# A change to a kernel

A Trainium2 kernel in raw Bass for eight cores. Each change is traced through the code before it is run; then its result is given, and at the end why.

## The inputs

From the reference program:

~~~python
kernel_name = 'mk_seq_preln_d1_jaxref_1024_f81518'
def setup_inputs(seed: int = 0):
    np.random.seed(seed)
    _w = jnp.asarray
    def _L0_attn_setup():
        import jax, jax.numpy as jnp
        import numpy as np
        EPS = 1e-08
        key = jax.random.key(seed)
        k0, k1, k2, k3 = jax.random.split(key, 4)
        B, S, D = (8, 2048, 1024)
        scale = 1.0 / np.sqrt(D)
        x = jax.random.normal(k0, (B, S, D), dtype=jnp.float32)
        Wq = jax.random.normal(k1, (D, D), dtype=jnp.float32) * scale
        Wk = jax.random.normal(k2, (D, D), dtype=jnp.float32) * scale
        Wv = jax.random.normal(k3, (D, D), dtype=jnp.float32) * scale
        return {'x': x, 'Wq': Wq, 'Wk': Wk, 'Wv': Wv}
    _L0_attn_in = _L0_attn_setup()
    def _L0_ffn_setup():
        import jax, jax.numpy as jnp
        import numpy as np
        BLOCK = 16
        _GRID = jnp.array([0.0, 0.5, 1.0, 1.5, 2.0, 3.0, 4.0, 6.0], dtype=jnp.float32)
        _MID = jnp.array([0.25, 0.75, 1.25, 1.75, 2.5, 3.5, 5.0], dtype=jnp.float32)
        def fp4_quant_dequant(x):
            shape = x.shape
            xb = x.reshape(shape[:-1] + (shape[-1] // BLOCK, BLOCK))
            scale = jnp.max(jnp.abs(xb), axis=-1, keepdims=True) / 6.0
            scale = jnp.maximum(scale, jnp.float32(1e-12))
            xn = xb / scale
            idx = jnp.searchsorted(_MID, jnp.abs(xn))
            q = _GRID[idx] * jnp.sign(xn) * scale
            return q.reshape(shape)
        def fp4_linear(x, w):
            xq = fp4_quant_dequant(x)
            wq = fp4_quant_dequant(w)
            return jnp.einsum('bsk,nk->bsn', xq, wq)
        key = jax.random.key(seed)
        k1, k2, k3, k4 = jax.random.split(key, 4)
        H, I = (1024, 2816)
        x = jax.random.normal(k1, (4, 4096, H), dtype=jnp.float32)
        w_gate = jax.random.normal(k2, (I, H), dtype=jnp.float32) * 0.02
        w_up = jax.random.normal(k3, (I, H), dtype=jnp.float32) * 0.02
        w_down = jax.random.normal(k4, (H, I), dtype=jnp.float32) * 0.02
        return {'x': x, 'w_gate': w_gate, 'w_up': w_up, 'w_down': w_down}
    _L0_ffn_in = _L0_ffn_setup()
    _d = {
        "L0_attn_x": _L0_attn_in["x"],
        "L0_attn_Wq": _L0_attn_in["Wq"],
        "L0_attn_Wk": _L0_attn_in["Wk"],
        "L0_attn_Wv": _L0_attn_in["Wv"],
        "L0_ffn_w_gate": _L0_ffn_in["w_gate"],
        "L0_ffn_w_up": _L0_ffn_in["w_up"],
        "L0_ffn_w_down": _L0_ffn_in["w_down"],
    }
    _x0 = _d["L0_attn_x"]
    _d["L0_attn_x"] = jax.random.normal(jax.random.fold_in(jax.random.key(seed), 1), (32, 2048, 1024), dtype=_x0.dtype)
    del _x0
    return _d
~~~

## The kernel

This version passes the check below. Parts that the changes do not touch are left out, as marked.

~~~python
import numpy as np
import ml_dtypes
import contextlib
import concourse.bass as bass
import concourse.mybir as mybir
from concourse.bass_utils import run_bass_kernel_spmd
dt = mybir.dt
F32, F16, I16 = dt.float32, dt.float16, dt.int16
ALU = mybir.AluOpType
ACT = mybir.ActivationFunctionType
AX = mybir.AxisListType
D = 1024
DFF = 2816
NCORES = 8
_c = np.float64(np.pi) / 512.0
PI_HI = float(np.float32(_c))
PI_LO = float(np.float32(_c - np.float64(np.float32(_c))))
SIXTH = 1.0 / 6.0
V_TH = [(0.25, 0.5), (0.75, 0.5)]
S_TH = [1.25, 1.75, 2.5, 3.5, 5.0]
SCALE_UP = 16384.0
ACT_CONSTS = [1e-5, 1e-8, -1.0, -0.5, -1.25, -1.75, -2.5, -3.5, -5.0]
_CONST_CACHE = {}
def host_consts():
# ... lines 25 to 30 left out
    ms = ((-ef + 512) % 1024) - 512
    mc[mc == -512] = 0
    ms[ms == -512] = 0
    MF = np.concatenate([mc, ms[:, 1:512]], axis=1).astype(np.int16)
    MA = np.ascontiguousarray(MF.T)
    aw = np.full(1024, 2.0 / 1024.0, dtype=np.float32)
    aw[0] = 1.0 / 1024.0
    aw[512] = 1.0 / 1024.0
    AW = np.ascontiguousarray(aw.reshape(8, 128).T)
    t = np.arange(128)
    U = (t[:, None] <= t[None, :]).astype(np.float16)
    ONESROW = np.ones((1, 128), dtype=np.float16)
    IDENT = np.eye(128, dtype=np.float16)
    _CONST_CACHE.update(MF=MF, MA=MA, AW=AW, U=U, ONESROW=ONESROW, IDENT=IDENT)
    return _CONST_CACHE
def build(nb, seq):
    NT = nb * (seq // 128)
    NCH = seq // 128
    rows = nb * seq
    nc = bass.Bass("TRN2", target_bir_lowering=False)
    h_x = nc.dram_tensor("x", [rows, D], F32, kind="ExternalInput").ap()
    h_wq = nc.dram_tensor("wq", [D, D], F32, kind="ExternalInput").ap()
    h_wk = nc.dram_tensor("wk", [D, D], F32, kind="ExternalInput").ap()
    h_wv = nc.dram_tensor("wv", [D, D], F32, kind="ExternalInput").ap()
    h_wg = nc.dram_tensor("wg", [DFF, D], F32, kind="ExternalInput").ap()
    h_wu = nc.dram_tensor("wu", [DFF, D], F32, kind="ExternalInput").ap()
    h_wd = nc.dram_tensor("wd", [D, DFF], F32, kind="ExternalInput").ap()
    h_mf = nc.dram_tensor("mf", [D, D], I16, kind="ExternalInput").ap()
    h_ma = nc.dram_tensor("ma", [D, D], I16, kind="ExternalInput").ap()
    h_aw = nc.dram_tensor("aw", [128, 8], F32, kind="ExternalInput").ap()
    h_u = nc.dram_tensor("u", [128, 128], F16, kind="ExternalInput").ap()
    h_ones = nc.dram_tensor("onesrow", [1, 128], F16, kind="ExternalInput").ap()
    h_id = nc.dram_tensor("ident", [128, 128], F16, kind="ExternalInput").ap()
    h_out = nc.dram_tensor("out", [rows, D], F32, kind="ExternalOutput").ap()
    h_x2 = nc.dram_tensor("x2spill", [rows, D], F32, kind="Internal").ap()
    h_wgq = nc.dram_tensor("wgq", [DFF, D], F16, kind="Internal").ap()
    h_wuq = nc.dram_tensor("wuq", [DFF, D], F16, kind="Internal").ap()
    h_wdq = nc.dram_tensor("wdq", [D, DFF], F16, kind="Internal").ap()
    es = contextlib.ExitStack()
    SB = lambda n, s, d=F32: es.enter_context(nc.sbuf_tensor(n, s, d))
    SEM = lambda n: es.enter_context(nc.semaphore(n))
    cpool = SB("cpool", [128, len(ACT_CONSTS)])
    for i, v in enumerate(ACT_CONSTS):
        nc.const_aps.register(F32, v, cpool[:, i:i + 1])
    u16 = SB("u16", [128, 128], F16)
    ones16 = SB("ones16", [1, 128], F16)
    onescol = SB("onescol", [128, 1], F16)
    id16 = SB("id16", [128, 128], F16)
    aw_sb = SB("aw_sb", [128, 8])
    mhalf = SB("mhalf", [128, 1])
    x2_sb = [SB(f"x2_{r}", [128, D]) for r in range(2)]
    PSA = [es.enter_context(nc.psum_tensor(f"psa{i}", [128, D], F32))
           for i in range(3)]
    PSD = es.enter_context(nc.psum_tensor("psd", [128, D], F32))
    PST = PSD[:, 0:512].bitcast(F16)
    PSC = PSD[:, 512:1024]
    scopeA = es.enter_context(contextlib.ExitStack())
    SA = lambda n, s, d=F32: scopeA.enter_context(nc.sbuf_tensor(n, s, d))
    G16 = {k: SA(f"g16_{k}", [128, 8 * D], F16) for k in "qkv"}
    A16 = SA("a16", [128, 8 * D], F16)
    x_sb = [SA(f"x_{r}", [128, D]) for r in range(2)]
    xln = [SA(f"xln_{r}", [128, D], F16) for r in range(2)]
    xlnT = [SA(f"xlnT_{r}", [128, D], F16) for r in range(2)]
    fqh = [SA(f"fqh_{r}", [128, D], F16) for r in range(2)]
    fk16 = SA("fk16", [128, D], F16)
    fq16 = SA("fq16", [128, D], F16)
    fkh = [SA(f"fkh_{r}", [128, D], F16) for r in range(2)]
    fv_s = [SA(f"fv_{r}", [128, D], F16) for r in range(2)]
    z_s = [SA(f"z_{r}", [128, D], F16) for r in range(2)]
    w_s = [SA(f"w_{r}", [128, D], F16) for r in range(2)]
    wT = [SA(f"wT_{r}", [128, D], F16) for r in range(2)]
    zt = [[SA(f"zt_{r}_{i}", [128, 511], F16) for i in range(3)] for r in range(2)]
    wt = [[SA(f"wt_{r}_{i}", [128, 511], F16) for i in range(3)] for r in range(2)]
    uu2 = [SA(f"uu_{r}", [128, D]) for r in range(2)]
    nn = {k: [SA(f"nn_{k}{r}", [128, 513], F16) for r in range(2)] for k in "qk"}
    stats = [SA(f"stats_{r}", [128, 12]) for r in range(2)]
    mv = [SA(f"mv_{r}", [128, 2]) for r in range(2)]
    vtmp = [SA(f"vtmp_{r}", [128, 1]) for r in range(2)]
    rln = [SA(f"rln_{r}", [128, 1]) for r in range(2)]
    chi = SA("chi", [1, nb * D], F16)
    clo = SA("clo", [1, nb * D], F16)
    with contextlib.ExitStack() as scopeP:
        SP = lambda n, s, d=F32: scopeP.enter_context(nc.sbuf_tensor(n, s, d))
        F16b = SP("f16b", [128, 8 * D], F16)
        W16 = SP("w16b", [128, 8 * D], F16)
        wraw = SP("wraw_0", [128, D])
        angb = SP("angb", [128, D])
        mfs = [SP(f"mfs_{r}", [128, D], I16) for r in range(2)]
    qraw = [SA(f"qraw_{i}", [128, D]) for i in range(2)]
    qbm = SA("qbm", [128, 64])
    qinv = SA("qinv", [128, 64])
    qsd = SA("qsd", [128, 64])
    q16b = SA("q16b", [128, D], F16)
    lbq = [SA(f"lbq_{i}", [128, D], F16) for i in range(5)]
    scopeA.close()
    wjobs = []
    for h_w, h_q, nrow in ((h_wg, h_wgq, 22), (h_wu, h_wuq, 22)):
        for i in range(nrow):
            wjobs.append((h_w, h_q, i, 0, D))
    for i in range(8):
        for cc_ in range(3):
            off = cc_ * D
            wjobs.append((h_wd, h_wdq, i, off, min(D, DFF - off)))
    NW = len(wjobs)
    s_const, s_ld, s_ang, s_sin, s_asc = map(SEM, ("const", "ld", "ang", "sin", "asc"))
    s_mf = [SEM("mf0"), SEM("mf1")]
    s_wraw, s_w16, s_gpe, s_g = map(SEM, ("wraw", "w16", "gpe", "g"))
    s_x = [SEM("xld0"), SEM("xld1")]
    s_bn, s_rs, s_xln, s_xadd = map(SEM, ("bn", "rs", "xln", "xadd"))
    s_tr, s_xlnT, s_kv, s_q = map(SEM, ("tr", "xlnT", "kv", "q"))
    s_fk, s_fv, s_fq = map(SEM, ("fk", "fv", "fq"))
    s_n = {"k": SEM("nk"), "q": SEM("nq")}
    s_u = {"k": SEM("uk"), "q": SEM("uq")}
    s_fh = {"k": SEM("fkh"), "q": SEM("fqh")}
    s_z, s_cum, s_psc, s_chi, s_clo = map(SEM, ("z", "cum", "psc", "chi", "clo"))
    s_w, s_wtr, s_wT, s_ir, s_x2 = map(SEM, ("w", "wtr", "wT", "ir", "x2"))
    s_x2st = [SEM("x2st0"), SEM("x2st1")]
    s_qld = [SEM("qld0"), SEM("qld1")]
    s_qs, s_lad, s_sign, s_qst = map(SEM, ("qs", "lad", "sign", "qst"))
    NL = 17
    def ladder(v, which, wid, nb16, src3, s_lad_, base, inv, sd, out3, bufs, s_sg, sg_val):
        ah, b1, b2, b3, b4 = bufs
        bc = lambda a: a.unsqueeze(2).broadcast_to((128, nb16, 16))
        a3 = lambda tens: tens[:, 0:wid].rearrange("p (b k) -> p b k", k=16)
        a2 = lambda tens: tens[:, 0:wid]
        if which in (0, 1):
            v.tensor_tensor(a3(ah), src3, bc(inv), ALU.mult).then_inc(s_lad_, 1)
            v.wait_ge(s_lad_, base + 1)
            v.scalar_tensor_tensor(a2(ah), a2(ah), -1.0, a2(ah), ALU.mult,
                                   ALU.max).then_inc(s_lad_, 1)
        if which in (0, 2):
            v.wait_ge(s_lad_, base + 2)
            v.tensor_scalar(a2(b3), a2(ah), 1.25, 0.5, ALU.is_gt, ALU.mult).then_inc(s_lad_, 1)
            v.tensor_scalar(a2(b4), a2(ah), 1.75, 0.5, ALU.is_gt, ALU.mult).then_inc(s_lad_, 1)
            v.wait_ge(s_lad_, base + 4)
            v.tensor_tensor(a2(b3), a2(b3), a2(b4), ALU.add).then_inc(s_lad_, 1)
            v.tensor_scalar(a2(b1), a2(ah), 0.25, 0.5, ALU.is_gt, ALU.mult).then_inc(s_lad_, 1)
            v.tensor_scalar(a2(b2), a2(ah), 0.75, 0.5, ALU.is_gt, ALU.mult).then_inc(s_lad_, 1)
            v.wait_ge(s_lad_, base + 7)
            v.tensor_tensor(a2(b1), a2(b1), a2(b2), ALU.add).then_inc(s_lad_, 1)
            v.wait_ge(s_lad_, base + 8)
            v.tensor_scalar(a2(b2), a2(ah), 2.5, 1.0, ALU.is_gt, ALU.mult).then_inc(s_lad_, 1)
            v.tensor_scalar(a2(b4), a2(ah), 3.5, 1.0, ALU.is_gt, ALU.mult).then_inc(s_lad_, 1)
            v.wait_ge(s_lad_, base + 10)
            v.tensor_tensor(a2(b2), a2(b2), a2(b4), ALU.add).then_inc(s_lad_, 1)
            v.wait_ge(s_lad_, base + 11)
            v.tensor_scalar(a2(b4), a2(ah), 5.0, 2.0, ALU.is_gt, ALU.mult).then_inc(s_lad_, 1)
            v.wait_ge(s_lad_, base + 12)
            v.tensor_tensor(a2(b2), a2(b2), a2(b4), ALU.add).then_inc(s_lad_, 1)
            v.wait_ge(s_lad_, base + 13)
            v.tensor_tensor(a2(b1), a2(b1), a2(b2), ALU.add).then_inc(s_lad_, 1)
            v.wait_ge(s_lad_, base + 14)
            v.tensor_tensor(a2(b1), a2(b1), a2(b3), ALU.add).then_inc(s_lad_, 1)
        if which in (0, 3):
            v.wait_ge(s_sg, sg_val)
            v.tensor_tensor(a3(b2), a3(b2), bc(sd), ALU.mult).then_inc(s_lad_, 1)
            v.wait_ge(s_lad_, base + 16)
            v.tensor_tensor(out3, a3(b1), a3(b2), ALU.mult).then_inc(s_lad_, 1)
    def b3d(ap):
        return ap.rearrange("p (b k) -> p b k", k=16)
    scopeB = es.enter_context(contextlib.ExitStack())
    SB2 = lambda n, s, d=F32: scopeB.enter_context(nc.sbuf_tensor(n, s, d))
    WgT = SB2("wgT", [128, 8 * DFF], F16)
    WuT = SB2("wuT", [128, 8 * DFF], F16)
    WdT = SB2("wdT", [128, 22 * D], F16)
    NX = 4
    xr = [SB2(f"xr_{i}", [128, D]) for i in range(NX)]
    st2 = [SB2(f"st2_{r}", [128, 12]) for r in range(2)]
    mv2 = [SB2(f"mv2_{r}", [128, 2]) for r in range(2)]
    ve2 = [SB2(f"ve2_{r}", [128, 1]) for r in range(2)]
    rs2 = [SB2(f"rs2_{r}", [128, 1]) for r in range(2)]
    nm2 = [SB2(f"nm2_{r}", [128, 1]) for r in range(2)]
    xf = SB2("xf", [128, D])
    xbm = SB2("xbm", [128, 64])
    xsd = SB2("xsd", [128, 64])
    xiv = SB2("xiv", [128, 64])
    xn = SB2("xn", [128, D], F16)
    xq = [SB2(f"xq_{r}", [128, D], F16) for r in range(2)]
    xqT = [SB2(f"xqT_{r}", [128, 8, 128], F16) for r in range(2)]
    sil = [SB2(f"sil_{i}", [128, 512]) for i in range(3)]
    hf = [SB2(f"hf_{m}", [128, 1024]) for m in range(3)]
    hbm = SB2("hbm", [128, 64])
    hsd = SB2("hsd", [128, 64])
    hiv = SB2("hiv", [128, 64])
    hn = SB2("hn", [128, 1024], F16)
    hq = [SB2(f"hq_{m}", [128, 1024], F16) for m in range(2)]
    hqT = [SB2(f"hqT_{r}", [128, 22, 128], F16) for r in range(2)]
    JCH = [(o, min(512, DFF - o)) for o in range(0, DFF, 512)]
    SEC = [(0, 1024), (1024, 1024), (2048, 768)]
    NJ = len(JCH)
    s_wl = SEM("wl")
    s_xr = [SEM(f"xr{i}") for i in range(NX)]
    s_bn2, s_rs2, s_xf = map(SEM, ("bn2", "rs2", "xf"))
    s_xqz = SEM("xqz")
    s_xqT = [SEM(f"xqT{r}") for r in range(2)]
    s_hqT = [[SEM(f"hqT{r}{m}") for m in range(3)] for r in range(2)]
    s_gu, s_sil, s_h, s_hqz = map(SEM, ("gu", "sil", "h", "hqz"))
    s_dn, s_res = map(SEM, ("dn", "res"))
    s_out = [SEM(f"out{i}") for i in range(NX)]
    def trow(t):
        return (t % nb) * seq + (t // nb) * 128
    def ffn_sync(sp):
        n = 0
        for kk in range(8):
            for dst, h_q in ((WgT, h_wgq), (WuT, h_wuq)):
                sp.dma_start(dst[:, kk * DFF:(kk + 1) * DFF],
                             h_q[0:DFF, kk * 128:(kk + 1) * 128],
                             transpose=True).then_inc(s_wl, 16)
        for gk in range(22):
            sp.dma_start(WdT[:, gk * D:(gk + 1) * D],
                         h_wdq[0:D, gk * 128:(gk + 1) * 128],
                         transpose=True).then_inc(s_wl, 16)
        def xload(t):
            if t >= NX:
                sp.wait_ge(s_out[t % NX], 16 * (t // NX))
            sp.dma_start(xr[t % NX][:], h_x2[trow(t):trow(t) + 128, :]).then_inc(s_xr[t % NX], 16)
        def xT(t):
            sp.wait_ge(s_xqz, 7 * t + 7)
            if t >= 2:
                sp.wait_ge(s_gu, NJ * (t - 1))
            sp.dma_start_transpose(xqT[t % 2][:], xq[t % 2][:]).then_inc(s_xqT[t % 2], 16)
        def hT(t, m):
            o, w = SEC[m]
            sp.wait_ge(s_hqz, 7 * (3 * t + m) + 7)
            if t >= 2:
                sp.wait_ge(s_dn, t - 1)
            sp.dma_start_transpose(hqT[t % 2][:, o // 128:(o + w) // 128, :],
                                   hq[(3 * t + m) % 2][:, 0:w]).then_inc(s_hqT[t % 2][m], 16)
        for t in range(min(NX - 1, NT)):
            xload(t)
        xT(0)
        for t in range(NT):
            if t + 1 < NT:
                xT(t + 1)
            hT(t, 0)
            hT(t, 1)
            hT(t, 2)
            if t + NX - 1 < NT:
                xload(t + NX - 1)
        for i in range(NX):
            n = len(range(i, NT, NX))
            if n:
                sp.wait_ge(s_out[i], 16 * n)
    def ffn_gpsimd(g):
        def stats(t):
            r = t % 2
            g.wait_ge(s_bn2, 3 * t + 3)
            if t >= 2:
                g.wait_ge(s_xf, t - 1)
            g.tensor_scalar(ve2[r][:], mv2[r][:, 1:2], 1e-5, None, ALU.add).then_inc(s_rs2, 1)
            g.wait_ge(s_rs2, 3 * t + 1)
            g.tensor_tensor(rs2[r][:], ve2[r][:], mhalf[:], ALU.pow).then_inc(s_rs2, 1)
            g.wait_ge(s_rs2, 3 * t + 2)
            g.tensor_scalar(nm2[r][:], mv2[r][:, 0:1], rs2[r][:], -1.0, ALU.mult,
                            ALU.mult).then_inc(s_rs2, 1)
        def store(t):
            g.wait_ge(s_res, t + 1)
            g.dma_start(h_out[trow(t):trow(t) + 128, :], xr[t % NX][:]).then_inc(s_out[t % NX], 16)
        stats(0)
        for t in range(NT):
            if t + 1 < NT:
                stats(t + 1)
            if t >= 1:
                store(t - 1)
        store(NT - 1)
    def ffn_scalar(s):
        def xnorm(t):
            s.wait_ge(s_rs2, 3 * t + 3)
            if t >= 1:
                s.wait_ge(s_xqz, 7 * (t - 1) + 4)
            s.activation(xf[:], xr[t % NX][:], ACT.Identity, bias=nm2[t % 2][:],
                         scale=rs2[t % 2][:]).then_inc(s_xf, 1)
        def silu(t, j):
            o, w = JCH[j]
            n = NJ * t + j
            s.wait_ge(s_gu, n + 1)
            if n >= 3:
                s.wait_ge(s_h, n - 2)
            s.activation(sil[n % 3][:, 0:w], PSA[n % 3][:, 0:w], ACT.Silu).then_inc(s_sil, 1)
        xnorm(0)
        for t in range(NT):
            silu(t, 0)
            if t + 1 < NT:
                xnorm(t + 1)
            for j in range(1, NJ):
                silu(t, j)
    def ffn_vector(v):
        def b3(ap):
            return ap.rearrange("p (b k) -> p b k", k=16)
        def bc(ap, n):
            return ap.unsqueeze(2).broadcast_to((128, n, 16))
        def xstats(t):
            r = t % 2
            v.wait_ge(s_xr[t % NX], 16 * (t // NX + 1))
            if t >= 2:
                v.wait_ge(s_rs2, 3 * (t - 1))
            v.bn_stats(st2[r][:, 0:6], xr[t % NX][:, 0:512]).then_inc(s_bn2, 1)
            v.bn_stats(st2[r][:, 6:12], xr[t % NX][:, 512:1024]).then_inc(s_bn2, 1)
            v.wait_ge(s_bn2, 3 * t + 2)
            v.bn_aggr(mv2[r][:], st2[r][:]).then_inc(s_bn2, 1)
        def quant_a(src, bm, sd, iv, dst, w, sem, base):
            nbk = w // 16
            v.tensor_reduce(bm[:, 0:nbk], b3(src), AX.X, ALU.max,
                            apply_absolute_value=True).then_inc(sem, 1)
            v.wait_ge(sem, base + 1)
            v.tensor_scalar(sd[:, 0:nbk], bm[:, 0:nbk], SCALE_UP / 6.0, SCALE_UP * 1e-12,
                            ALU.mult, ALU.max).then_inc(sem, 1)
            v.wait_ge(sem, base + 2)
            v.reciprocal(iv[:, 0:nbk], sd[:, 0:nbk]).then_inc(sem, 1)
            v.wait_ge(sem, base + 3)
            v.tensor_tensor(b3(dst), b3(src), bc(iv[:, 0:nbk], nbk), ALU.mult).then_inc(sem, 1)
        def quant_b(n16, sd, dst, w, sem, base):
            nbk = w // 16
            bits = n16.bitcast(I16)
            v.wait_ge(sem, base + 4)
            v.tensor_scalar(bits, bits, 255.0, None, ALU.add).then_inc(sem, 1)
            v.wait_ge(sem, base + 5)
            v.tensor_scalar(bits, bits, -512, None, ALU.bitwise_and).then_inc(sem, 1)
            v.wait_ge(sem, base + 6)
            v.tensor_tensor(b3(dst), b3(n16), bc(sd[:, 0:nbk], nbk), ALU.mult).then_inc(sem, 1)
        def xquant_a(t):
            v.wait_ge(s_xf, t + 1)
            if t >= 1:
                v.wait_ge(s_xqz, 7 * t)
            quant_a(xf[:], xbm, xsd, xiv, xn[:], D, s_xqz, 7 * t)
        def xquant_b(t):
            if t >= 2:
                v.wait_ge(s_xqT[t % 2], 16 * (t // 2))
            quant_b(xn[:], xsd, xq[t % 2][:], D, s_xqz, 7 * t)
        def hmul(t, j):
            o, w = JCH[j]
            n = NJ * t + j
            m = j // 2
            v.wait_ge(s_sil, n + 1)
            if t >= 1:
                v.wait_ge(s_hqz, 7 * (3 * (t - 1) + m) + 4)
            v.tensor_tensor(hf[m][:, o - 1024 * m:o - 1024 * m + w], sil[n % 3][:, 0:w],
                            PSA[n % 3][:, 512:512 + w], ALU.mult).then_inc(s_h, 1)
        def hquant(t, m):
            o, w = SEC[m]
            n = 3 * t + m
            v.wait_ge(s_h, NJ * t + 2 * m + 2)
            if n >= 1:
                v.wait_ge(s_hqz, 7 * n)
            quant_a(hf[m][:, 0:w], hbm, hsd, hiv, hn[:, 0:w], w, s_hqz, 7 * n)
            if n >= 2:
                t2, m2 = divmod(n - 2, 3)
                v.wait_ge(s_hqT[t2 % 2][m2], 16 * (t2 // 2 + 1))
            quant_b(hn[:, 0:w], hsd, hq[n % 2][:, 0:w], w, s_hqz, 7 * n)
        def tail(t):
            v.wait_ge(s_dn, t + 1)
            v.tensor_tensor(xr[t % NX][:], xr[t % NX][:], PSD[:], ALU.add).then_inc(s_res, 1)
        xstats(0)
        xquant_a(0)
        xquant_b(0)
        for t in range(NT):
            nxt = t + 1 < NT
            if nxt:
                xstats(t + 1)
            hmul(t, 0)
            if nxt:
                xquant_a(t + 1)
            hmul(t, 1)
            if nxt:
                xquant_b(t + 1)
            hmul(t, 2)
            hquant(t, 0)
            hmul(t, 3)
            hmul(t, 4)
            hquant(t, 1)
            hmul(t, 5)
            hquant(t, 2)
            if t >= 1:
                tail(t - 1)
        tail(NT - 1)
    def ffn_tensor(pe):
        def gu(t, j):
            o, w = JCH[j]
            n = NJ * t + j
            r = t % 2
            if j == 0:
                pe.wait_ge(s_xqT[r], 16 * (t // 2 + 1))
            if n >= 3:
                pe.wait_ge(s_h, n - 2)
            for kk in range(8):
                pe.matmul(PSA[n % 3][:, 0:w], xqT[r][:, kk, :],
                          WgT[:, kk * DFF + o: kk * DFF + o + w],
                          start=(kk == 0), stop=(kk == 7))
                mm = pe.matmul(PSA[n % 3][:, 512:512 + w], xqT[r][:, kk, :],
                               WuT[:, kk * DFF + o: kk * DFF + o + w],
                               start=(kk == 0), stop=(kk == 7))
            mm.then_inc(s_gu, 1)
        def down(t):
            r = t % 2
            for m in range(3):
                pe.wait_ge(s_hqT[r][m], 16 * (t // 2 + 1))
            if t >= 1:
                pe.wait_ge(s_res, t)
            for gk in range(22):
                for hh in range(2):
                    mm = pe.matmul(PSD[:, hh * 512:(hh + 1) * 512], hqT[r][:, gk, :],
                                   WdT[:, gk * D + hh * 512: gk * D + (hh + 1) * 512],
                                   start=(gk == 0), stop=(gk == 21))
            mm.then_inc(s_dn, 1)
        pe.wait_ge(s_wl, 16 * 38)
        for t in range(NT):
            for j in range(NJ):
                gu(t, j)
            if t >= 1:
                down(t - 1)
        down(NT - 1)
    block = es.enter_context(nc.Block())
    def sync(sp):
        for t in range(NT):
            b, c = t % nb, t // nb
            r = t % 2
            row0 = b * seq + c * 128
            if t >= 2:
                sp.wait_ge(s_x2, t - 1)
            sp.dma_start(x_sb[r][:], h_x[row0:row0 + 128, :]).then_inc(s_x[r], 16)
        sp.wait_ge(s_lad, NL * NW)
        sp.wait_ge(s_qst, 16 * NW)
        sp.wait_ge(s_x2, NT)
        sp.wait_ge(s_ir, NT)
        for r in range(2):
            sp.wait_ge(s_x2st[r], 16 * (NT // 2))
        ffn_sync(sp)
    def gpsimd(g):
        for i, cv in enumerate(ACT_CONSTS):
            g.memset(cpool[:, i:i + 1], cv).then_inc(s_const, 1)
        g.memset(mhalf[:], -0.5).then_inc(s_const, 1)
        g.memset(onescol[:], 1.0).then_inc(s_const, 1)
        def a_stats(t):
            r = t % 2
            g.wait_ge(s_bn, 3 * t + 3)
            if t >= 2:
                g.wait_ge(s_xln, t - 1)
            g.tensor_scalar(vtmp[r][:], mv[r][:, 1:2], 1e-5, None, ALU.add).then_inc(s_rs, 1)
            g.wait_ge(s_rs, 2 * t + 1)
            g.tensor_tensor(rln[r][:], vtmp[r][:], mhalf[:], ALU.pow).then_inc(s_rs, 1)
            g.wait_ge(s_xln, t + 1)
            g.tensor_tensor(x_sb[r][:], x_sb[r][:], xln[r][:], ALU.add).then_inc(s_xadd, 1)
        g.wait_ge(s_const, len(ACT_CONSTS) + 2)
        a_stats(0)
        for t in range(NT):
            b, c = t % nb, t // nb
            r = t % 2
            row0 = b * seq + c * 128
            if t + 1 < NT:
                a_stats(t + 1)
            g.wait_ge(s_x2, t + 1)
            g.dma_start(h_x2[row0:row0 + 128, :], x2_sb[r][:]).then_inc(s_x2st[r], 16)
        ffn_gpsimd(g)
    def scalar(s):
        s.dma_start(u16[:], h_u).then_inc(s_ld, 16)
        s.dma_start(ones16[:], h_ones).then_inc(s_ld, 16)
        s.dma_start(id16[:], h_id).then_inc(s_ld, 16)
        s.dma_start(aw_sb[:], h_aw).then_inc(s_ld, 16)
        s.wait_ge(s_const, len(ACT_CONSTS) + 2)
        for ec in range(8):
            r = ec % 2
            if ec >= 2:
                s.wait_ge(s_ang, 2 * (ec - 1))
            s.dma_start(mfs[r][:], h_mf[ec * 128:(ec + 1) * 128, :]).then_inc(s_mf[r], 16)
            s.wait_ge(s_ang, 2 * ec + 2)
            s.activation(F16b[:, ec * D:(ec + 1) * D], angb[:], ACT.Sin).then_inc(s_sin, 1)
        for ki, h_w in enumerate((h_wq, h_wk, h_wv)):
# ... lines 498 to 508 left out
        def evac_fkfv(t):
            r = t % 2
            s.wait_ge(s_kv, t + 1)
            if t >= 1:
                s.wait_ge(s_fh["k"], 2 * t)
            s.copy(fk16[:], PSA[0][:]).then_inc(s_fk, 1)
            if t >= 2:
                s.wait_ge(s_z, 6 * (t - 1))
            s.copy(fv_s[r][:], PSA[1][:]).then_inc(s_fv, 1)
        def norm(t, kn, srct):
            r = t % 2
# ... lines 520 to 533 left out
        def q_load(wi):
            h_w, h_q, i, coff, wid = wjobs[wi]
            if wi >= 2:
                s.wait_ge(s_lad, NL * (wi - 2) + 2)
                s.wait_ge(s_sign, wi - 1)
            s.dma_start(qraw[wi % 2][:, 0:wid],
                        h_w[i * 128:(i + 1) * 128, coff:coff + wid]).then_inc(s_qld[wi % 2], 16)
        def q_sign(wi):
            h_w, h_q, i, coff, wid = wjobs[wi]
            s.wait_ge(s_lad, NL * wi + 15)
            s.activation(lbq[2][:, 0:wid], qraw[wi % 2][:, 0:wid], ACT.Sign).then_inc(s_sign, 1)
        def q_store(wi):
            h_w, h_q, i, coff, wid = wjobs[wi]
            s.wait_ge(s_lad, NL * wi + 17)
            s.dma_start(h_q[i * 128:(i + 1) * 128, coff:coff + wid],
                        q16b[:, 0:wid]).then_inc(s_qst, 16)
# ... lines 550 to 552 left out
        for t in range(NT):
# ... lines 554 to 561 left out
            if t >= 1:
                s.wait_ge(s_fh["q"], 2 * t)
            s.copy(fq16[:], PSA[0][:]).then_inc(s_fq, 1)
            s.wait_ge(s_fq, t + 1)
            s.wait_ge(s_n["k"], 6 * t + 6)
# ... lines 567 to 569 left out
            if c < NCH - 1:
                for hh in range(2):
                    s.wait_ge(s_psc, 2 * t + hh + 1)
                    s.wait_ge(s_cum, t + 1)
                    if t >= 1:
                        s.wait_ge(s_clo, 2 * t + hh)
                    s.copy(chi[0:1, bs + hh * 512: bs + (hh + 1) * 512],
                           PSC[0:1, 0:512]).then_inc(s_chi, 1)
            s.wait_ge(s_wtr, t + 1)
            if t >= 2:
                s.wait_ge(s_ir, t - 1)
            s.copy(wT[r][:], PST).then_inc(s_wT, 1)
            if t + 1 < NT:
                evac_fkfv(t + 1)
# ... lines 584 to 591 left out
    def vector(v):
        def angle(i):
            r = i % 2
            v.wait_ge(s_mf[r], 16 * (i // 2 + 1))
            if i >= 1:
                v.wait_ge(s_sin, i)
            v.tensor_scalar(angb[:], mfs[r][:], PI_HI, None, ALU.mult).then_inc(s_ang, 1)
            v.wait_ge(s_ang, 2 * i + 1)
            v.scalar_tensor_tensor(angb[:], mfs[r][:], PI_LO, angb[:], ALU.mult,
                                   ALU.add).then_inc(s_ang, 1)
        for ec in range(8):
            angle(ec)
        for ki, kn in enumerate("qkv"):
# ... lines 605 to 610 left out
            for dc in range(8):
                v.wait_ge(s_gpe, 8 * ki + dc + 1)
                v.tensor_copy(G16[kn][:, dc * D:(dc + 1) * D], PSA[0][:]).then_inc(s_g, 1)
        v.wait_ge(s_ld, 64)
        for rc in range(8):
# ... lines 616 to 634 left out
        def ln_tr(t):
            r = t % 2
            v.wait_ge(s_tr, t + 1)
            if t >= 2:
                v.wait_ge(s_q, t - 1)
            v.tensor_copy(xlnT[r][:], PST).then_inc(s_xlnT, 1)
        def usum(t, kn):
            r = t % 2
            uux = uu2[r]
            v.wait_ge(s_n[kn], 6 * t + 2)
            v.tensor_tensor(uux[:, 1:512], uux[:, 1:512], uux[:, 513:1024],
                            ALU.add).then_inc(s_u[kn], 1)
        def unit(t, kn, srct, dst):
            r = t % 2
            v.wait_ge(s_n[kn], 6 * t + 6)
            if kn == "q" and t >= 2:
                v.wait_ge(s_w, 6 * (t - 1))
            if kn == "k" and t >= 2:
                v.wait_ge(s_z, 6 * (t - 1))
            v.tensor_tensor(dst[r][:, 0:513], srct[:, 0:513], nn[kn][r][:],
                            ALU.mult).then_inc(s_fh[kn], 1)
            v.tensor_tensor(dst[r][:, 513:1024], srct[:, 513:1024], nn[kn][r][:, 1:512],
                            ALU.mult).then_inc(s_fh[kn], 1)
# ... lines 658 to 679 left out
        def q_lad(wi, which):
            h_w, h_q, i, coff, wid = wjobs[wi]
            nb16 = wid // 16
            if which == 3 and wi >= 1:
                v.wait_ge(s_qst, 16 * wi)
            ladder(v, which, wid, nb16, b3d(qraw[wi % 2][:, 0:wid]), s_lad, NL * wi,
                   qinv[:, 0:nb16], qsd[:, 0:nb16], b3d(q16b[:, 0:wid]), lbq,
                   s_sign, wi + 1)
# ... lines 688 to 693 left out
        for t in range(NT):
# ... lines 695 to 734 left out
            if t >= 2:
                v.wait_ge(s_wtr, t - 1)
            v.tensor_tensor(w_[:, 0:513], PSA[2][:, 0:513], q_[:, 0:513],
                            ALU.mult).then_inc(s_w, 1)
            v.tensor_tensor(wtr[0][:], PSA[2][:, 513:1024], q_[:, 513:1024],
                            ALU.mult).then_inc(s_w, 1)
            v.wait_ge(s_w, 6 * t + 2)
            v.tensor_tensor(w_[:, 1:512], w_[:, 1:512], wtr[0][:], ALU.add).then_inc(s_w, 1)
            v.tensor_tensor(wtr[1][:], PSA[2][:, 513:1024], q_[:, 1:512],
                            ALU.mult).then_inc(s_w, 1)
            v.tensor_tensor(wtr[2][:], PSA[2][:, 1:512], q_[:, 513:1024],
                            ALU.mult).then_inc(s_w, 1)
            v.wait_ge(s_w, 6 * t + 5)
# ... lines 748 to 753 left out
            if t >= 2:
                v.wait_ge(s_x2st[r], 16 * (t // 2))
            v.tensor_tensor(x2_sb[r][:], x_sb[r][:], PSA[2][:], ALU.add).then_inc(s_x2, 1)
            if t < NW:
                q_lad(t, 3)
# ... lines 759 to 763 left out
    def tensor(pe):
        for ki, kn in enumerate("qkv"):
            for dc in range(8):
                if ki + dc > 0:
                    pe.wait_ge(s_g, 8 * ki + dc)
                for ec in range(8):
# ... lines 770 to 773 left out
                    for hh in range(2):
                        mm = pe.matmul(
                            PSA[0][:, hh * 512:(hh + 1) * 512],
                            W16[:, ec * D + dc * 128: ec * D + (dc + 1) * 128],
                            F16b[:, ec * D + hh * 512: ec * D + (hh + 1) * 512],
                            start=(ec == 0), stop=(ec == 7))
                mm.then_inc(s_gpe, 1)
        def ln_tr(t):
            r = t % 2
            pe.wait_ge(s_xln, t + 1)
            if t >= 1:
                pe.wait_ge(s_xlnT, t)
            if t >= 2:
                pe.wait_ge(s_wT, t - 1)
            for j in range(8):
                mm = pe.transpose(PST[:, j * 128:(j + 1) * 128],
                                  xln[r][:, j * 128:(j + 1) * 128], id16[:])
            mm.then_inc(s_tr, 1)
        def projkv(t):
            r = t % 2
            pe.wait_ge(s_xlnT, t + 1)
            if t >= 1:
                pe.wait_ge(s_fq, t)
                pe.wait_ge(s_fv, t)
            for kk in range(8):
                for kn, psi in (("k", 0), ("v", 1)):
                    for hh in range(2):
                        mm = pe.matmul(
                            PSA[psi][:, hh * 512:(hh + 1) * 512],
                            xlnT[r][:, kk * 128:(kk + 1) * 128],
                            G16[kn][:, kk * D + hh * 512: kk * D + (hh + 1) * 512],
                            start=(kk == 0), stop=(kk == 7))
            mm.then_inc(s_kv, 1)
        pe.wait_ge(s_ld, 64)
        pe.wait_ge(s_const, len(ACT_CONSTS) + 2)
# ... lines 809 to 812 left out
        for t in range(NT):
# ... lines 814 to 816 left out
            pe.wait_ge(s_fk, t + 1)
            for kk in range(8):
                for hh in range(2):
                    mm = pe.matmul(
                        PSA[0][:, hh * 512:(hh + 1) * 512],
                        xlnT[r][:, kk * 128:(kk + 1) * 128],
                        G16["q"][:, kk * D + hh * 512: kk * D + (hh + 1) * 512],
                        start=(kk == 0), stop=(kk == 7))
            mm.then_inc(s_q, 1)
            if t + 1 < NT:
                ln_tr(t + 1)
# ... lines 828 to 833 left out
            for hh in range(2):
                pe.wait_ge(s_z, 6 * t + (6 if hh else 3))
                mm = pe.matmul(PSA[2][:, hh * 512:(hh + 1) * 512], u16[:],
                               z_s[r][:, hh * 512:(hh + 1) * 512],
                               start=True, stop=(c == 0))
                if c > 0:
                    pe.matmul(PSA[2][:, hh * 512:(hh + 1) * 512], ones16[:],
                              chi[0:1, bs + hh * 512: bs + (hh + 1) * 512],
                              start=False, stop=False)
                    mm = pe.matmul(PSA[2][:, hh * 512:(hh + 1) * 512], ones16[:],
                                   clo[0:1, bs + hh * 512: bs + (hh + 1) * 512],
                                   start=False, stop=True)
            mm.then_inc(s_cum, 1)
            if c < NCH - 1:
                for hh in range(2):
                    if 2 * t + hh > 0:
                        pe.wait_ge(s_clo, 2 * t + hh)
                    mm = pe.matmul(PSC[0:1, 0:512], onescol[:],
                                   z_s[r][:, hh * 512:(hh + 1) * 512],
                                   start=True, stop=(c == 0))
                    if c > 0:
                        pe.matmul(PSC[0:1, 0:512], ones16[0:1, 0:1],
                                  chi[0:1, bs + hh * 512: bs + (hh + 1) * 512],
                                  start=False, stop=False)
                        mm = pe.matmul(PSC[0:1, 0:512], ones16[0:1, 0:1],
                                       clo[0:1, bs + hh * 512: bs + (hh + 1) * 512],
                                       start=False, stop=True)
                    mm.then_inc(s_psc, 1)
            pe.wait_ge(s_w, 6 * t + 6)
            if t + 1 < NT:
# ... lines 864 to 866 left out
            for j in range(8):
                mm = pe.transpose(PST[:, j * 128:(j + 1) * 128],
                                  w_s[r][:, j * 128:(j + 1) * 128], id16[:])
            mm.then_inc(s_wtr, 1)
            pe.wait_ge(s_wT, t + 1)
            for kk in range(8):
                for hh in range(2):
                    mm = pe.matmul(PSA[2][:, hh * 512:(hh + 1) * 512],
                                   wT[r][:, kk * 128:(kk + 1) * 128],
                                   A16[:, kk * D + hh * 512: kk * D + (hh + 1) * 512],
                                   start=(kk == 0), stop=(kk == 7))
            mm.then_inc(s_ir, 1)
        pe.wait_ge(s_x2, NT)
        ffn_tensor(pe)
# ... lines 881 to 887 left out
def kernel(L0_attn_x, L0_attn_Wq, L0_attn_Wk, L0_attn_Wv,
           L0_ffn_w_gate, L0_ffn_w_up, L0_ffn_w_down):
    x = np.ascontiguousarray(np.asarray(L0_attn_x, dtype=np.float32))
    B, S, _ = x.shape
# ... lines 892 to 915 left out
~~~

## The check

Each version is built for the chip and then run in the instruction-level simulator with its race detector on. The run must end, and the outputs must be finite and agree with the reference within bounds. A version can fail by a data race, a semaphore race, a deadlock, NaN or inf, wrong values, a read of memory that it has not written, or a refusal by the build. The simulator fills memory that was never written with NaN and refuses most reads of bytes that still belong to an earlier tile.

## Change 1, to the kernel above

~~~diff
--- before.py
+++ after.py
@@ -84,6 +84,7 @@
     PSD = es.enter_context(nc.psum_tensor("psd", [128, D], F32))
     PST = PSD[:, 0:512].bitcast(F16)
     PSC = PSD[:, 512:1024]
+    PTR = [PSA[2][:, 0:512].bitcast(F16), PSA[2][:, 512:1024].bitcast(F16)]
     scopeA = es.enter_context(contextlib.ExitStack())
     SA = lambda n, s, d=F32: scopeA.enter_context(nc.sbuf_tensor(n, s, d))
     G16 = {k: SA(f"g16_{k}", [128, 8 * D], F16) for k in "qkv"}
@@ -207,7 +208,7 @@
     xn = SB2("xn", [128, D], F16)
     xq = [SB2(f"xq_{r}", [128, D], F16) for r in range(2)]
     xqT = [SB2(f"xqT_{r}", [128, 8, 128], F16) for r in range(2)]
-    sil = [SB2(f"sil_{i}", [128, 512]) for i in range(3)]
+    sil = [SB2(f"sil_{i}", [128, 512]) for i in range(2)]
     hf = [SB2(f"hf_{m}", [128, 1024]) for m in range(3)]
     hbm = SB2("hbm", [128, 64])
     hsd = SB2("hsd", [128, 64])
@@ -222,8 +223,7 @@
     s_xr = [SEM(f"xr{i}") for i in range(NX)]
     s_bn2, s_rs2, s_xf = map(SEM, ("bn2", "rs2", "xf"))
     s_xqz = SEM("xqz")
-    s_xqT = [SEM(f"xqT{r}") for r in range(2)]
-    s_hqT = [[SEM(f"hqT{r}{m}") for m in range(3)] for r in range(2)]
+    s_xtr, s_xqT, s_htr, s_hqT = map(SEM, ("xtr", "xqT", "htr", "hqT"))
     s_gu, s_sil, s_h, s_hqz = map(SEM, ("gu", "sil", "h", "hqz"))
     s_dn, s_res = map(SEM, ("dn", "res"))
     s_out = [SEM(f"out{i}") for i in range(NX)]
@@ -244,29 +244,10 @@
             if t >= NX:
                 sp.wait_ge(s_out[t % NX], 16 * (t // NX))
             sp.dma_start(xr[t % NX][:], h_x2[trow(t):trow(t) + 128, :]).then_inc(s_xr[t % NX], 16)
-        def xT(t):
-            sp.wait_ge(s_xqz, 7 * t + 7)
-            if t >= 2:
-                sp.wait_ge(s_gu, NJ * (t - 1))
-            sp.dma_start_transpose(xqT[t % 2][:], xq[t % 2][:]).then_inc(s_xqT[t % 2], 16)
-        def hT(t, m):
-            o, w = SEC[m]
-            sp.wait_ge(s_hqz, 7 * (3 * t + m) + 7)
-            if t >= 2:
-                sp.wait_ge(s_dn, t - 1)
-            sp.dma_start_transpose(hqT[t % 2][:, o // 128:(o + w) // 128, :],
-                                   hq[(3 * t + m) % 2][:, 0:w]).then_inc(s_hqT[t % 2][m], 16)
         for t in range(min(NX - 1, NT)):
             xload(t)
-        xT(0)
-        for t in range(NT):
-            if t + 1 < NT:
-                xT(t + 1)
-            hT(t, 0)
-            hT(t, 1)
-            hT(t, 2)
-            if t + NX - 1 < NT:
-                xload(t + NX - 1)
+        for t in range(NX - 1, NT):
+            xload(t)
         for i in range(NX):
             n = len(range(i, NT, NX))
             if n:
@@ -304,16 +285,35 @@
             o, w = JCH[j]
             n = NJ * t + j
             s.wait_ge(s_gu, n + 1)
-            if n >= 3:
-                s.wait_ge(s_h, n - 2)
-            s.activation(sil[n % 3][:, 0:w], PSA[n % 3][:, 0:w], ACT.Silu).then_inc(s_sil, 1)
+            if n >= 2:
+                s.wait_ge(s_h, n - 1)
+            s.activation(sil[n % 2][:, 0:w], PSA[n % 2][:, 0:w], ACT.Silu).then_inc(s_sil, 1)
+        def xT(t):
+            s.wait_ge(s_xtr, t + 1)
+            if t >= 2:
+                s.wait_ge(s_gu, NJ * (t - 1))
+            s.copy(xqT[t % 2][:].rearrange("p a b -> p (a b)"), PTR[1]).then_inc(s_xqT, 1)
+        def hT(t, m):
+            o, w = SEC[m]
+            s.wait_ge(s_htr, 3 * t + m + 1)
+            if t >= 2:
+                s.wait_ge(s_dn, t - 1)
+            s.copy(hqT[t % 2][:, o // 128:(o + w) // 128, :].rearrange("p a b -> p (a b)"),
+                   PTR[0][:, 0:w]).then_inc(s_hqT, 1)
         xnorm(0)
+        xT(0)
         for t in range(NT):
             silu(t, 0)
             if t + 1 < NT:
                 xnorm(t + 1)
             for j in range(1, NJ):
                 silu(t, j)
+                if t >= 1 and 2 <= j < 5:
+                    hT(t - 1, j - 2)
+            if t + 1 < NT:
+                xT(t + 1)
+        for m in range(3):
+            hT(NT - 1, m)
     def ffn_vector(v):
         def b3(ap):
             return ap.rearrange("p (b k) -> p b k", k=16)
@@ -355,7 +355,7 @@
             quant_a(xf[:], xbm, xsd, xiv, xn[:], D, s_xqz, 7 * t)
         def xquant_b(t):
             if t >= 2:
-                v.wait_ge(s_xqT[t % 2], 16 * (t // 2))
+                v.wait_ge(s_xtr, t - 1)
             quant_b(xn[:], xsd, xq[t % 2][:], D, s_xqz, 7 * t)
         def hmul(t, j):
             o, w = JCH[j]
@@ -364,8 +364,8 @@
             v.wait_ge(s_sil, n + 1)
             if t >= 1:
                 v.wait_ge(s_hqz, 7 * (3 * (t - 1) + m) + 4)
-            v.tensor_tensor(hf[m][:, o - 1024 * m:o - 1024 * m + w], sil[n % 3][:, 0:w],
-                            PSA[n % 3][:, 512:512 + w], ALU.mult).then_inc(s_h, 1)
+            v.tensor_tensor(hf[m][:, o - 1024 * m:o - 1024 * m + w], sil[n % 2][:, 0:w],
+                            PSA[n % 2][:, 512:512 + w], ALU.mult).then_inc(s_h, 1)
         def hquant(t, m):
             o, w = SEC[m]
             n = 3 * t + m
@@ -374,8 +374,7 @@
                 v.wait_ge(s_hqz, 7 * n)
             quant_a(hf[m][:, 0:w], hbm, hsd, hiv, hn[:, 0:w], w, s_hqz, 7 * n)
             if n >= 2:
-                t2, m2 = divmod(n - 2, 3)
-                v.wait_ge(s_hqT[t2 % 2][m2], 16 * (t2 // 2 + 1))
+                v.wait_ge(s_htr, n - 1)
             quant_b(hn[:, 0:w], hsd, hq[n % 2][:, 0:w], w, s_hqz, 7 * n)
         def tail(t):
             v.wait_ge(s_dn, t + 1)
@@ -409,21 +408,20 @@
             n = NJ * t + j
             r = t % 2
             if j == 0:
-                pe.wait_ge(s_xqT[r], 16 * (t // 2 + 1))
-            if n >= 3:
-                pe.wait_ge(s_h, n - 2)
+                pe.wait_ge(s_xqT, t + 1)
+            if n >= 2:
+                pe.wait_ge(s_h, n - 1)
             for kk in range(8):
-                pe.matmul(PSA[n % 3][:, 0:w], xqT[r][:, kk, :],
+                pe.matmul(PSA[n % 2][:, 0:w], xqT[r][:, kk, :],
                           WgT[:, kk * DFF + o: kk * DFF + o + w],
                           start=(kk == 0), stop=(kk == 7))
-                mm = pe.matmul(PSA[n % 3][:, 512:512 + w], xqT[r][:, kk, :],
+                mm = pe.matmul(PSA[n % 2][:, 512:512 + w], xqT[r][:, kk, :],
                                WuT[:, kk * DFF + o: kk * DFF + o + w],
                                start=(kk == 0), stop=(kk == 7))
             mm.then_inc(s_gu, 1)
         def down(t):
             r = t % 2
-            for m in range(3):
-                pe.wait_ge(s_hqT[r][m], 16 * (t // 2 + 1))
+            pe.wait_ge(s_hqT, 3 * t + 3)
             if t >= 1:
                 pe.wait_ge(s_res, t)
             for gk in range(22):
@@ -432,12 +430,37 @@
                                    WdT[:, gk * D + hh * 512: gk * D + (hh + 1) * 512],
                                    start=(gk == 0), stop=(gk == 21))
             mm.then_inc(s_dn, 1)
+        def xtr(t):
+            pe.wait_ge(s_xqz, 7 * t + 7)
+            if t >= 1:
+                pe.wait_ge(s_xqT, t)
+            for kk in range(8):
+                mm = pe.transpose(PTR[1][:, kk * 128:(kk + 1) * 128],
+                                  xq[t % 2][:, kk * 128:(kk + 1) * 128], id16[:])
+            mm.then_inc(s_xtr, 1)
+        def htr(t, m):
+            o, w = SEC[m]
+            n = 3 * t + m
+            pe.wait_ge(s_hqz, 7 * n + 7)
+            if n >= 1:
+                pe.wait_ge(s_hqT, n)
+            for kk in range(w // 128):
+                mm = pe.transpose(PTR[0][:, kk * 128:(kk + 1) * 128],
+                                  hq[n % 2][:, kk * 128:(kk + 1) * 128], id16[:])
+            mm.then_inc(s_htr, 1)
         pe.wait_ge(s_wl, 16 * 38)
+        xtr(0)
         for t in range(NT):
             for j in range(NJ):
                 gu(t, j)
+                if t >= 1 and 2 <= j < 5:
+                    htr(t - 1, j - 2)
+            if t + 1 < NT:
+                xtr(t + 1)
             if t >= 1:
                 down(t - 1)
+        for m in range(3):
+            htr(NT - 1, m)
         down(NT - 1)
     block = es.enter_context(nc.Block())
     def sync(sp):
~~~

### Trace

1. The diff, hunk by hunk.
 - `PTR`: two F16 views of `PSA[2]`, one per half (2 KiB each, 1024 F16 columns).
 - `sil`: three buffers become two.
 - Semaphores: the lists `s_xqT[r]` and `s_hqT[r][m]` become single `s_xqT`, `s_hqT`; `s_xtr`, `s_htr` are new.
 - `ffn_sync`: `xT`, `hT` DMA transposes removed; the remaining `xload` calls run in one loop.
 - `ffn_scalar`: `silu` uses index `n % 2`; new copies `xT`, `hT` from `PTR` into `xqT`, `hqT`.
 - `ffn_vector`: `xquant_b` waits on `s_xtr`, `hmul` uses `n % 2`, `hquant` waits on `s_htr`.
 - `ffn_tensor`: `gu` uses `PSA[n % 2]`, `down` waits on `s_hqT`; new `xtr`, `htr` transposes, placed between the `gu` calls.

2. Is `PTR` legal and free? `PSA[2][:, 0:512]` is 512 fp32 columns, one 2 KiB bank, and `PTR[1]` is the next bank. The F16 bitcast has the same form as `PST`. Each `pe.transpose` reads an F16 [128,128] tile against `id16` and writes 128 F16 columns at an even start. The Trainium skill's PSUM page says that a 2-byte transpose writes pairs into aligned words and clears the bank's bits without accumulating; with unit step and even runs each element lands at its own address. `id16` is taken with `SB` before `scopeA`, so closing `scopeA` does not release it, and `pe.wait_ge(s_ld, 64)` covers its load. Earlier users of `PSA[2]` end with the `x2_sb` add, and PE passes `pe.wait_ge(s_x2, NT)` before `ffn_tensor`. Nothing wrong here.

3. Can `xqT` or `PTR[1]` be overwritten early? `xtr(0)` waits `s_xqz >= 7`, the last multiply of `quant_b`. `xT(0)` waits `s_xtr >= 1`, and `gu(0,0)` waits `s_xqT >= 1`. `xtr(1)` waits `s_xqz >= 14` and `s_xqT >= 1`, so the copy out of `PTR[1]` is complete before the bank is rewritten. `xT(2)` waits `s_gu >= 6`, all six `gu` of tile 0, before writing `xqT[0]`. On Vector, `xquant_b(2)` waits `s_xtr >= 1` before writing `xq[0]`. Each of these semaphores is incremented only by compute instructions of one engine, so the merged counts are unambiguous. The x path closes.

4. Does two-deep `PSA`/`sil` hold? `gu` with n = 2 waits `s_h >= 1`, so `hmul` 0 has read `PSA[0]`, and that `hmul` itself waited for `s_sil >= 1`, so the silu read is over too. `silu` with n = 2 waits `s_h >= 1` before rewriting `sil[0]`. For n = 8, `gu(1,2)` waits `s_h >= 7`: the six of tile 0 plus `hmul(1,0)`. The data are protected, but this is a tighter tie from PE to Vector than the old `n - 2` with three buffers, and it matters next.

5. Who may rewrite `hq`, and when? `hquant(t, m)` with n = 3t+m has two `hq` buffers and
`if n >= 2: v.wait_ge(s_htr, n - 1)`.
For tile 0: n = 0 and n = 1 do not wait. `hquant(0,2)`, n = 2, writes `hq[0]` and waits `s_htr >= 1`, the increment of `htr(0,0)`. Formerly the DMA queue on the sync engine performed this transpose with no `gu` call in front of it. Where is `htr(0,0)` now?

6. PE order, unrolled: `xtr(0)`; `gu(0,0)` to `gu(0,5)`; for t = 0 the test `t >= 1` fails, so no `htr`; `xtr(1)`; then t = 1: `gu(1,0)`, `gu(1,1)`, `gu(1,2)`, and only after that `htr(0,0)`, since `2 <= j < 5` first holds at j = 2 and the call follows `gu(t, j)`. After it come `gu(1,3)`, `htr(0,1)`, and so on. The waits on the engine's stream are met in program order, so `htr(0,0)` cannot start while `gu(1,2)` is blocked at its wait.

7. Vector order for t = 0: `xstats(1)`, `hmul(0,0)`, `xquant_a(1)`, `hmul(0,1)`, `xquant_b(1)`, `hmul(0,2)`, `hquant(0,0)`, `hmul(0,3)`, `hmul(0,4)`, `hquant(0,1)`, `hmul(0,5)`, `hquant(0,2)`. Then t = 1: `xstats(2)`, `hmul(1,0)`.
So `s_h` reaches 6 at `hmul(0,5)`, and its seventh increment comes only after `hquant(0,2)` has passed its wait.

8. Walk the values at the seam.
 - PE: `gu(1,0)`, n = 6, waits `s_h >= 5`: met. `gu(1,1)`, n = 7, waits `s_h >= 6`: met after `hmul(0,5)`. `gu(1,2)`, n = 8, waits `s_h >= 7`.
 - Vector: `hquant(0,2)` completes `quant_a` and then waits `s_htr >= 1`, with `s_htr` at 0.
 - `s_h` = 7 needs `hmul(1,0)`, which stands behind `hquant(0,2)`.
 - `s_htr` = 1 needs `htr(0,0)`, which stands behind `gu(1,2)`.
 The two engines wait on each other. Is there another incrementer? `s_htr` is incremented only in `htr`, and `s_h` only in `hmul`. Neither wait can be met.

9. Does the cycle depend on the tile count? It needs t = 1 to exist, so NT >= 2. `NT = nb * (seq // 128)`; with seq 2048 there are 16 chunks per batch, and a 32-batch input over eight cores gives nb = 4, hence NT = 64. The exact call is in the omitted host part, but the printed input sizes put NT far above 1.

10. Does anything else stop the run earlier? Scalar's sequence is `xnorm(0)`, `xT(0)`, `silu(0,0)`, `xnorm(1)`, `silu(0,1..5)`, `xT(1)`, `silu(1,0)`; all of these waits are served by the values above. `xnorm(2)` waits `s_rs2 >= 9`, which needs `xstats(2)`, also behind `hquant(0,2)`, so Scalar stalls as well. Sync's `xload(3)` has no `s_out` wait, and `xload(4)` waits `s_out[0] >= 16`, which never comes after the stall. The copies in `xT` flatten a contiguous 8 x 128 tile to 1024 F16 columns, matching `PTR[1]`; `hT` flattens 8 or 6 blocks to 1024 or 768, matching `w`. Scalar may read PSUM at any dtype that is element-aligned. Space shrinks by one `sil` buffer.

11. Weighing. The PSUM views, the x path and the two-deep buffers are ordered by explicit waits, and no race appears in the part that runs. The h path has a closed cycle, met on every schedule: `hquant(0,2)` needs `htr(0,0)`, that stands after `gu(1,2)`, that needs `hmul(1,0)`, and that stands after `hquant(0,2)`. The forecast is a hang in the FFN phase at the seam between tile 0 and tile 1.

Verdict before the run: it deadlocks (chance of passing: 3 in 100).

### Result

The version deadlocked.

~~~text
DeadlockException: Deadlock detected!
simulate(): machine quiescent with 5 timeline(s) still parked — deadlock:
  Core 0: DVE waits for PE, PE waits for DVE.
  Core 0: DVE is stuck at I-13862 (EventSemaphore, just before kernel.py:346): htr (Sem159) is 0 and must be >= 1. PE I-27105 (Matmult, kernel.py:448) would add 1, but comes 25 instructions after I-27080, where PE is stuck; 191 more instructions would add to it.
  Core 0: PE is stuck at I-27080 (EventSemaphore, just before kernel.py:415): h (Sem163) is 6 and must be >= 7. DVE I-13877 (TensorTensor, kernel.py:367) would add 1, but comes 15 instructions after I-13862, where DVE is stuck; 377 more instructions would add to it.
  Core 0: PL is stuck at I-944 (EventSemaphore, just before kernel.py:261): bn2 (Sem153) is 6 and must be >= 9. DVE I-13871 (BNStats, kernel.py:327) would add 1, but comes 9 instructions after I-13862, where DVE is stuck; 185 more instructions would add to it.
  Core 0: ACT is stuck at I-4959 (EventSemaphore, just before kernel.py:282): rs2 (Sem154) is 6 and must be >= 9. PL I-946 (TensorScalarPtr, kernel.py:261) would add 1, but comes 2 instructions after I-944, where PL is stuck; 185 more instructions would add to it.
  Core 0: SP is stuck at I-220 (EventSemaphore, just before kernel.py:246): out0 (Sem167) is 0 and must be >= 16. PL I-952 (DMACopy, kernel.py:269) would add 16, but comes 8 instructions after I-944, where PL is stuck; 15 more instructions would add to it.
~~~

## Trying a fix

Step 8 found this fault: DVE is stuck in `hquant(0,2)` with `htr` 0 below 1, PE in `gu(1,2)` with `h` 6 below 7. PL, ACT and SP stall behind them. A repair must issue `htr(t-1,0)` before `gu(t,2)`, with the matching `hT` copies moved alike.

~~~diff
--- before.py
+++ after.py
@@ -309,6 +309,6 @@
             for j in range(1, NJ):
                 silu(t, j)
-                if t >= 1 and 2 <= j < 5:
-                    hT(t - 1, j - 2)
+                if t >= 1 and 1 <= j < 4:
+                    hT(t - 1, j - 1)
             if t + 1 < NT:
                 xT(t + 1)
@@ -454,6 +454,6 @@
             for j in range(NJ):
                 gu(t, j)
-                if t >= 1 and 2 <= j < 5:
-                    htr(t - 1, j - 2)
+                if t >= 1 and 1 <= j < 4:
+                    htr(t - 1, j - 1)
             if t + 1 < NT:
                 xtr(t + 1)
~~~

`gu(1,1)` needs only `h` 6, so `htr(0,0)` runs and frees `hquant(0,2)`, then `hmul(1,0)` and `gu(1,2)`. `htr(0,1)` needs `hT(0,0)`, which follows `silu(1,1)`; `htr(0,2)` follows `gu(1,3)`, before `hquant(1,1)` needs it. The same order serves every later tile and the last one. No count or space changes. The remaining risk is a fault in PSUM or aliasing that the hang hid, and it looks small. Chance of passing: 90 in 100.

The patched version passed the check.

The run confirms that with `htr` and `hT` one `gu` earlier the two streams finish with right values; it is not run on a chip. The patch cures the fault and gives up one `gu` of distance before each `htr` inside the loop. "A repair must issue `htr(t-1,0)` before `gu(t,2)`" is false: a third `hq` buffer, with the reuse wait counted three transposes back, would also break the cycle. The cycle passes through no `hT` copy either, so it does not force the copies to move. The two edits were not tested apart.

## Why change 1 failed

The rule comes from the code: each engine meets its waits in stream order, and two `hq` buffers let `hquant` run only two transposes ahead. In the kernel before the change the sync engine's `hT(0, 0)` did the transpose, behind no `gu` of tile 1, and three `PSA` slots asked less of `s_h`.

A chip would hang too: the waits are real semaphores, and the Trainium skill's page on debugging hangs lists an unsatisfiable set of waits as a cause (not run).

The trace in hindsight. The forecast was right, by the true cause; steps 6 to 8 decided it. Step 9 inferred NT = 64 past the left-out host part; the message confirms it: 1 + 191 remaining increments of `htr` make 3 × 64, and 6 + 1 + 377 for `h` make 6 × 64. Step 10's downstream stalls also appear: `rs2` at 6 of 9 for `xnorm(2)`, `out0` at 0 of 16 for `xload(4)`. The patched version keeps the `PTR` views, the x path and the two-deep buffers, so the simulator passes them; the chip's behaviour there is not run.

To carry over. When work moves from a separate queue into another engine's stream, unroll both streams across the first tile boundary and check that the instruction which releases each buffer-reuse wait has in front of it, in its own stream, only waits that are met by work which does not itself stand behind that buffer-reuse wait, directly or through another engine. Here moving the transposes and their copies one `gu` earlier was enough.
